# Weight-preparation pipeline of the first batch started two steps earlier, with its per-group work split in two on tiles of two jobs per group

A Trainium2 kernel in raw Bass, reviewed for correctness before it was run.

## The reference

~~~python
import numpy as np
import jax
import jax.numpy as jnp
def _softmax(x, axis=-1):
    return jax.nn.softmax(x, axis=axis)
def _gelu(x):
    return jax.nn.gelu(x, approximate=True)
def _silu(x):
    return jax.nn.silu(x)
def _sigmoid(x):
    return jax.nn.sigmoid(x)
def _layernorm(x, axis=-1, eps=1e-05):
    m = jnp.mean(x, axis=axis, keepdims=True)
    v = jnp.var(x, axis=axis, keepdims=True)
    return (x - m) / jnp.sqrt(v + eps)
def _scatter_add(tgt, idx, src, axis=0):
    return tgt.at[idx].add(src)
def _segment_sum(src, seg, n):
    return jax.ops.segment_sum(src, seg, n)
kernel_name = 'mk_xattn_ffn_d1_seqx_r2_16bc8c'
def setup_inputs(seed: int=0):
    np.random.seed(seed)
    _w = jnp.asarray
    def _rec_inputs():
        import jax
        import jax.numpy as jnp
        _rk = jax.random.key(seed)
        x = -0.0003929 + 0.9999 * jax.random.normal(jax.random.fold_in(_rk, 1), (4, 1024, 1024), jnp.float32)
        _lenS = 1024 - jax.random.randint(jax.random.fold_in(_rk, 7), (4,), 0, max(1, 1024 // 4) + 1, jnp.int32)
        _lenS2 = 1024 - jax.random.randint(jax.random.fold_in(_rk, 8), (4,), 0, max(1, 1024 // 4) + 1, jnp.int32)
        _ctx_2048P = jax.random.normal(jax.random.fold_in(_rk, 11), (4, 16, 1024), jnp.float32)
        _ctx_2048c = jax.random.dirichlet(jax.random.fold_in(_rk, 511), 0.3 * jnp.ones((16,), jnp.float32), (4, 1024))
        _ctx_2048t = jnp.einsum('bsk,bkd->bsd', _ctx_2048c, _ctx_2048P)
        _ctx_2048t = _ctx_2048t * jax.lax.rsqrt(jnp.mean(jnp.square(_ctx_2048t)) + 1e-12) * 0.953939
        ctx_2048 = 2.81802e-05 + 1.00001 * (_ctx_2048t + 0.3 * jax.random.normal(jax.random.fold_in(_rk, 611), (4, 1024, 1024), jnp.float32))
        return (x, ctx_2048)
    x, ctx_2048 = _rec_inputs()
    def _L0_xattn_setup():
        import jax, jax.numpy as jnp
        import numpy as np
        HIDDEN = 1024
        NUM_HEADS = 16
        HEAD_DIM = HIDDEN // NUM_HEADS
        CHUNK = 512
        SCALE = HEAD_DIM ** (-0.5)
        def _chunked_causal_attention(q, k, v):
            B, H, S, D = q.shape
            n_chunks = S // CHUNK
            kc = k.reshape(B, H, n_chunks, CHUNK, D).transpose(2, 0, 1, 3, 4)
            vc = v.reshape(B, H, n_chunks, CHUNK, D).transpose(2, 0, 1, 3, 4)
            j0s = jnp.arange(n_chunks) * CHUNK
            q_idx = jnp.arange(S)[:, None]
            k_off = jnp.arange(CHUNK)[None, :]
            out0 = jnp.zeros_like(q)
            m0 = jnp.full((B, H, S, 1), -jnp.inf, dtype=q.dtype)
            s0 = jnp.zeros((B, H, S, 1), dtype=q.dtype)
            def step(carry, inputs):
                out, m, s = carry
                kj, vj, j0 = inputs
                scores = jnp.einsum('bhqd,bhkd->bhqk', q, kj) * SCALE
                causal = j0 + k_off > q_idx
                scores = jnp.where(causal[None, None], -jnp.inf, scores)
                chunk_max = scores.max(axis=-1, keepdims=True)
                new_m = jnp.maximum(m, chunk_max)
                exp_old = jnp.exp(m - new_m)
                exp_c = jnp.exp(scores - new_m)
                new_s = s * exp_old + exp_c.sum(axis=-1, keepdims=True)
                out = out * (s / new_s) * exp_old + jnp.einsum('bhqk,bhkd->bhqd', exp_c / new_s, vj)
                return ((out, new_m, new_s), None)
            (out, _, _), _ = jax.lax.scan(step, (out0, m0, s0), (kc, vc, j0s))
            return out
        key = jax.random.key(seed)
        kq, kk, kv = jax.random.split(key, 3)
        B, S = (2, 2048)
        return {'query': jax.random.normal(kq, (B, S, HIDDEN), dtype=jnp.float32), 'key': jax.random.normal(kk, (B, S, HIDDEN), dtype=jnp.float32), 'value': jax.random.normal(kv, (B, S, HIDDEN), dtype=jnp.float32)}
    _L0_xattn_all = _L0_xattn_setup()
    _L0_xattn_in = {k: v for k, v in _L0_xattn_all.items() if k in ()}
    del _L0_xattn_all
    def _L0_ffn_setup():
        import jax, jax.numpy as jnp
        import numpy as np
        NBITS = 4
        OUT_F = 1024
        IN_F = 1024
        def _bit_ste(w, nbits):
            step = float(2 ** nbits - 1)
            w = jnp.clip(w, -1.0, 1.0)
            return jnp.round(jnp.abs(w) * step) / step * jnp.sign(w)
        key = jax.random.key(seed)
        ks = jax.random.split(key, 6)
        ex = np.arange(NBITS - 1, -1, -1)
        exps = jnp.asarray(2.0 ** ex / (2.0 ** NBITS - 1), dtype=jnp.float32)
        inp = {'input': jax.random.normal(ks[0], (8, 1024, IN_F), dtype=jnp.float32), 'pweight': jax.random.normal(ks[1], (OUT_F, IN_F, NBITS), dtype=jnp.float32), 'nweight': jax.random.normal(ks[2], (OUT_F, IN_F, NBITS), dtype=jnp.float32), 'exps': exps, 'bexps': exps, 'mask_weight': jnp.ones((NBITS,), dtype=jnp.float32), 'scale': jnp.array([0.05], dtype=jnp.float32), 'pbias': jax.random.uniform(ks[3], (OUT_F, NBITS), dtype=jnp.float32, minval=0.0, maxval=float(2 ** NBITS - 1)) // 1.0 % 2.0, 'nbias': jax.random.uniform(ks[4], (OUT_F, NBITS), dtype=jnp.float32, minval=0.0, maxval=float(2 ** NBITS - 1)) // 1.0 % 2.0, 'biasscale': jnp.array([0.05], dtype=jnp.float32)}
        return inp
    _L0_ffn_all = _L0_ffn_setup()
    _L0_ffn_in = {k: v for k, v in _L0_ffn_all.items() if k in ('pweight', 'nweight', 'exps', 'bexps', 'mask_weight', 'scale', 'pbias', 'nbias', 'biasscale')}
    del _L0_ffn_all
    return {'x': x, 'ctx_2048': ctx_2048, 'L0_ffn_pweight': _L0_ffn_in['pweight'], 'L0_ffn_nweight': _L0_ffn_in['nweight'], 'L0_ffn_exps': _L0_ffn_in['exps'], 'L0_ffn_bexps': _L0_ffn_in['bexps'], 'L0_ffn_mask_weight': _L0_ffn_in['mask_weight'], 'L0_ffn_scale': _L0_ffn_in['scale'], 'L0_ffn_pbias': _L0_ffn_in['pbias'], 'L0_ffn_nbias': _L0_ffn_in['nbias'], 'L0_ffn_biasscale': _L0_ffn_in['biasscale']}
def reference(x, ctx_2048, L0_ffn_pweight, L0_ffn_nweight, L0_ffn_exps, L0_ffn_bexps, L0_ffn_mask_weight, L0_ffn_scale, L0_ffn_pbias, L0_ffn_nbias, L0_ffn_biasscale):
    import jax
    import jax.numpy as jnp
    def _L0_xattn_ref(query, key, value):
        import jax, jax.numpy as jnp
        import numpy as np
        HIDDEN = 1024
        NUM_HEADS = 16
        HEAD_DIM = HIDDEN // NUM_HEADS
        CHUNK = 512
        SCALE = HEAD_DIM ** (-0.5)
        def _chunked_causal_attention(q, k, v):
            B, H, S, D = q.shape
            n_chunks = S // CHUNK
            kc = k.reshape(B, H, n_chunks, CHUNK, D).transpose(2, 0, 1, 3, 4)
            vc = v.reshape(B, H, n_chunks, CHUNK, D).transpose(2, 0, 1, 3, 4)
            j0s = jnp.arange(n_chunks) * CHUNK
            q_idx = jnp.arange(S)[:, None]
            k_off = jnp.arange(CHUNK)[None, :]
            out0 = jnp.zeros_like(q)
            m0 = jnp.full((B, H, S, 1), -jnp.inf, dtype=q.dtype)
            s0 = jnp.zeros((B, H, S, 1), dtype=q.dtype)
            def step(carry, inputs):
                out, m, s = carry
                kj, vj, j0 = inputs
                scores = jnp.einsum('bhqd,bhkd->bhqk', q, kj) * SCALE
                causal = j0 + k_off > q_idx
                scores = jnp.where(causal[None, None], -jnp.inf, scores)
                chunk_max = scores.max(axis=-1, keepdims=True)
                new_m = jnp.maximum(m, chunk_max)
                exp_old = jnp.exp(m - new_m)
                exp_c = jnp.exp(scores - new_m)
                new_s = s * exp_old + exp_c.sum(axis=-1, keepdims=True)
                out = out * (s / new_s) * exp_old + jnp.einsum('bhqk,bhkd->bhqd', exp_c / new_s, vj)
                return ((out, new_m, new_s), None)
            (out, _, _), _ = jax.lax.scan(step, (out0, m0, s0), (kc, vc, j0s))
            return out
        B, S, _ = query.shape
        q = query.reshape(B, S, NUM_HEADS, HEAD_DIM).transpose(0, 2, 1, 3)
        k = key.reshape(B, S, NUM_HEADS, HEAD_DIM).transpose(0, 2, 1, 3)
        v = value.reshape(B, S, NUM_HEADS, HEAD_DIM).transpose(0, 2, 1, 3)
        out = _chunked_causal_attention(q, k, v)
        return out.transpose(0, 2, 1, 3).reshape(B, S, HIDDEN)
    def _L0_ffn_ref(input, pweight, nweight, exps, bexps, mask_weight, scale, pbias, nbias, biasscale):
        import jax, jax.numpy as jnp
        import numpy as np
        NBITS = 4
        OUT_F = 1024
        IN_F = 1024
        def _bit_ste(w, nbits):
            step = float(2 ** nbits - 1)
            w = jnp.clip(w, -1.0, 1.0)
            return jnp.round(jnp.abs(w) * step) / step * jnp.sign(w)
        temp = 1.0
        mask = jax.nn.sigmoid(mask_weight)
        soft = jax.nn.sigmoid(temp * pweight) - jax.nn.sigmoid(temp * nweight)
        weight = jnp.einsum('oin,n->oi', soft, exps * mask) * scale[0]
        bias_raw = jnp.einsum('on,n->o', pbias - nbias, bexps)
        bias = _bit_ste(bias_raw, NBITS) * biasscale[0]
        return jnp.einsum('bsi,oi->bso', input, weight) + bias
    x = x + _L0_xattn_ref(_layernorm(x, axis=-1), ctx_2048, ctx_2048)
    x = x + _L0_ffn_ref(_layernorm(x, axis=-1), L0_ffn_pweight, L0_ffn_nweight, L0_ffn_exps, L0_ffn_bexps, L0_ffn_mask_weight, L0_ffn_scale, L0_ffn_pbias, L0_ffn_nbias, L0_ffn_biasscale)
    return x
_drawn_inputs = setup_inputs
def setup_inputs(seed=0):
    import zlib
    import numpy as np
    out = dict(_drawn_inputs(seed))
    spreads = {'L0_ffn_mask_weight': (1.0, 0.6)}
    factors = {'L0_ffn_bexps': 4.447, 'L0_ffn_pbias': 4.604, 'L0_ffn_nbias': 4.522}
    for name, (base, spread) in spreads.items():
        noise = np.random.default_rng([zlib.crc32(name.encode()), seed]).standard_normal(out[name].shape)
        drawn = base * np.exp(spread * noise) if base else spread * noise
        out[name] = jnp.asarray(drawn.astype(out[name].dtype))
    for name, factor in factors.items():
        out[name] = (out[name] * factor).astype(out[name].dtype)
    return out
~~~

## The kernel before

This version passed the check below.

Parts that the change does not touch are left out, as marked.

~~~python
import math
from contextlib import ExitStack
import concourse.bass as bass
from concourse import mybir
ALU = mybir.AluOpType
ACT = mybir.ActivationFunctionType
AX_X = mybir.AxisListType.X
F32 = mybir.dt.float32
F16 = mybir.dt.float16
BF16 = mybir.dt.bfloat16
P = 128
B, SEQ, DM = 4, 1024, 1024
NT = SEQ // P
H, D = 16, 64
KT_N = DM // P
NBITS = 4
EPS = 1e-5
SCALE = D ** -0.5
LAG = 5
GROUP = 4
P_SHIFT = 10 * math.log(2)
MASKED = -1e30
ROUND = 1.5 * 2 ** 23
HPJ = [4, 4, 2, 2, 1, 1, 1, 1]
JPG = [GROUP // h for h in HPJ]
JOBS = [H // h for h in HPJ]
JOB0 = [sum(JOBS[:i]) for i in range(NT + 1)]
HEAD_STRIDE = [128, 256, 512, 512, 1024, 1024, 1024, 1024]
def has_linear(b, i):
    return not (isinstance(b, int) and b == 0 and i < LAG)
def has_weights(b, i):
    return isinstance(b, int) and b == 0 and i < 4
def weight_tiles_after(i, g):
    k = 4 * i + g
    return ([(k - 3) // 2] if k % 2 and k >= 3 else []) + ([7] if k == 15 else [])
def looped(i):
    return max(3 * JPG[i], JOBS[i] - 2)
def uses_of(first):
    b = 0 if first else 1
    seq = []
    def scores_ahead(i, steps):
        return [("S", *ahead(i, q)) for q in steps if ahead(i, q)]
    for i in range(NT):
        seq += [("QT", i)] + scores_ahead(i, [1])
        for g in range(3):
            seq += [(name, i) for name in turns(b, i, g)]
            seq += scores_ahead(i, steps_of_group(i, g))
            seq += [("WT", o) for o in weight_tiles_after(i, g)] if has_weights(b, i) else []
        seq += [(name, i) for name in turns(b, i, 3)]
        seq += scores_ahead(i, range(3 * JPG[i] + 2, JOBS[i]))
        seq += [("S", NT, 0), ("S", NT, 1)] if i == NT - 1 else []
        seq += [("WT", o) for o in weight_tiles_after(i, 3)] if has_weights(b, i) else []
        seq += [("FFN", i)] if has_linear(b, i) else []
        seq += [("S", i + 1, 2)]
# ... lines 55 to 65 left out
USE_FIRST, USE_LATER = uses_of(True), uses_of(False)
USE_BASE = 6
USE_LATER_BASE = USE_BASE + len(USE_FIRST)
class Use:
    def __init__(self, const, run=0):
# ... lines 71 to 74 left out
        self.free = const - const % 2 + run
        self.wait_free = not (isinstance(run, int) and const + run < 2)
def use(b, *key):
    if key[:2] == ("S", 0) and key[2] < 3:
# ... lines 79 to 137 left out
def build(nc, x, ctx_in, pweight, nweight, exps, bexps, mask_weight, scale, pbias, nbias, biasscale, out):
# ... lines 139 to 141 left out
    WCH = 256
    NWCH = DM // WCH
    pw_t = pweight.rearrange("(o p) (c k) n -> o c p (k n)", p=P, k=WCH)
    nw_t = nweight.rearrange("(o p) (c k) n -> o c p (k n)", p=P, k=WCH)
    with ExitStack() as stack:
        def sb(name, shape, dt):
            return stack.enter_context(nc.sbuf_tensor(name, shape, dt))
        def sem(name):
            return stack.enter_context(nc.semaphore(name))
# ... lines 151 to 193 left out
        slot = stack.enter_context(nc.psum_tensor("slot", [P, 2, 1024], F32))
        ptb = stack.enter_context(nc.psum_tensor("ptb", [P, 2, 512], F32))
        oacc = stack.enter_context(nc.psum_tensor("oacc", [P, 8 * 2 * D], F32))
# ... lines 197 to 229 left out
        def dve_wait_apart(column, s, value):
            nc.vector.wait_ge(s, value)
            nc.vector.memset(gate[:, column:column + 1], 0.0)
        def pool_wait_apart(column, s, value):
            nc.gpsimd.wait_ge(s, value)
            nc.gpsimd.tensor_tensor(gate[:, column:column + 1], half_neg[:, :], half_neg[:, :], ALU.add)
        block = stack.enter_context(nc.Block())
        @block.sync
        def _(sp):
# ... lines 239 to 257 left out
            def load_w(n):
                if n >= 4:
                    sp.wait_ge(w_step, NBITS * (n - 3))
                sp.dma_start(pairs[n % 4][0], pw_t[n // NWCH, n % NWCH]).then_inc(w_in[n % 4], 16)
                sp.dma_start(pairs[n % 4][1], nw_t[n // NWCH, n % NWCH]).then_inc(w_in[n % 4], 16)
            for at, src in ((0, exps), (4, bexps), (8, mask_weight), (12, scale), (13, biasscale)):
                n = src.shape[0]
# ... lines 265 to 275 left out
            swap(Use(1), 0)
            keep_v(0, 0, None)
            def section(b, i):
                t = tile(b, i)
                load_x(b, i + 3, t + 3)
                load_c(b, i + 2, t + 2)
                if isinstance(b, int) and b == 0 and i == 4:
                    sp.wait_ge(w_step, NBITS * 32)
                if i < NT - 1:
                    keep_v(t + 1, i + 1, None)
                swap(use(b, "QT", i), i + 1)
                if i == NT - 1:
                    keep_v(t + 1, i + 1, b * JOB0[NT] + JOB0[NT])
                if has_weights(b, i):
                    for n in range(max(8 * i + 2, 4), min(8 * i + 10, 32)):
                        load_w(n)
                if has_linear(b, i):
                    store(use(b, "FFN", i), t - LAG, i - LAG)
            def store(u, t, k):
                sp.wait_ge(slot_released[u.slot], u.released)
                dst = out_t[t] if isinstance(t, int) else out_t[bass.ds(t, 1)].rearrange("a p d -> (a p) d")
                sp.dma_start(dst, xb[:, k % 2, :]).then_inc(out_done[k % 2], 16)
            batches(sp, section)
            for k in range(LAG):
# ... lines 300 to 304 left out
        def _(pe):
# ... lines 306 to 308 left out
            def scores(j):
                i = j.i
                take(j.use)
                for hh in range(j.heads):
                    h = j.head0 + hh
                    base = hh * HEAD_STRIDE[i]
                    for w in range((i + 4) // 4):
# ... lines 316 to 322 left out
                        if diagonal:
                            dst = slot[:, j.use.slot, base + i * P:base + (i + 1) * P]
                            last = pe.matmul(dst, idb[:, :], maskb[:, :], start=False, stop=True,
                                             skip_group_check=True)
                last.then_inc(slot_filled[j.use.slot], 2)
            def scores_of_new_tile(b, i, j):
                for name in ("QT", "KT"):
# ... lines 330 to 335 left out
            def transpose_p(j):
                pe.wait_ge(slot_released[j.use.slot], j.use.released)
                for c in range(j.chunks):
# ... lines 339 to 341 left out
                    for k in range(4 * c, min(4 * c + 4, j.blocks)):
                        last = pe.transpose(ptb[:, c, (k - 4 * c) * P:(k - 4 * c + 1) * P],
                                            p32[:, j.par, k * P:(k + 1) * P], id32[:, :])
                    last.then_inc(pt_filled[c], 1)
            def values(j, g):
                i = j.i
# ... lines 348 to 353 left out
                for hh in range(j.heads):
# ... lines 355 to 357 left out
                    for blk in range(i + 1):
# ... lines 359 to 362 left out
                        last = pe.matmul(oacc[:, bass.ds(at, D)], pt_lo[:, j.par, cols], v16[:, blk, h, 0:D],
                                         start=False, stop=blk == i, skip_group_check=True)
                last.then_inc(pv_done, 1)
            def turn(u, src):
                take(u)
                for k in range(16):
                    last = pe.transpose(slot16[:, u.slot, k, :], src(k), id16[:, :])
                last.then_inc(slot_filled[u.slot], 2)
            def turn_q(u, t):
                pe.wait_ge(q_lo, t + 1)
# ... lines 373 to 379 left out
            def linear(u, turned, yt, halves=(0, 1)):
# ... lines 381 to 385 left out
                for half in halves:
# ... lines 387 to 391 left out
                    if half == 0:
                        last.then_inc(linear_half, 1)
                if 1 in halves:
                    last.then_inc(slot_filled[u.slot], 2)
            pe.wait_ge(pool_const, 10)
            pe.wait_ge(bias_step, 18)
            for j in range(8):
                last = pe.matmul(slot[:, 0, j * P:(j + 1) * P], ones32[:, :], bdiag[:, j, :], start=True, stop=True)
            last.then_inc(slot_filled[0], 2)
            turn_q(Use(1), 0)
            turn_k(Use(2), 0, 0)
# ... lines 403 to 409 left out
            def section(b, i):
# ... lines 411 to 435 left out
                def turn_weights(g):
                    for o in weight_tiles_after(i, g) if has_weights(b, i) else ():
                        pe.wait_ge(w_lo, o + 1)
                        turn(use(b, "WT", o), lambda k: y16[:, k // KT_N, k % KT_N, :])
                def turn_k_y(names):
# ... lines 441 to 475 left out
        def _(act):
            def exponentials(j):
                act.wait_ge(mx_ready, j.number + 1)
                nc.scalar.activation(nb[:, j.par, 0:j.heads], mx[:, j.par, 0:j.heads], ACT.Copy, bias=P_SHIFT,
                                     scale=-SCALE).then_inc(nb_ready, 1)
                act.wait_ge(nb_ready, j.number + 1)
                for hh in range(j.heads):
                    base = hh * HEAD_STRIDE[j.i]
                    last = nc.scalar.activation(
                        p32[:, j.par, hh * j.keys:(hh + 1) * j.keys], slot[:, j.use.slot, base:base + j.keys],
                        ACT.Exp, bias=nb[:, j.par, hh:hh + 1], scale=SCALE,
                        accum_out=rowsum[:, j.i % 2, bass.ds(j.head0 + hh, 1)])
                last.then_inc(slot_released[j.use.slot], 2)
            def high_parts(j):
                if not (isinstance(j.number, int) and j.number < 2):
                    act.wait_ge(pv_done, j.number - 1)
                for c in range(j.chunks):
                    act.wait_ge(pt_filled[c], j.chunk_number(c) + 1)
                    n = (min(4 * c + 4, j.blocks) - 4 * c) * P
                    nc.scalar.copy(pt_hi[:, j.par, 512 * c:512 * c + n], ptb[:, c, 0:n]).then_inc(hi_ready[c], 1)
            def output(b, i, g, pv):
                gn = 4 * tile(b, i) + g
                if not (isinstance(gn, int) and gn == 0):
                    act.wait_ge(osb_added, gn)
                act.wait_ge(pv_done, pv)
                nc.scalar.copy(osb[:, :, :].rearrange("p k c -> p (k c)"),
                               oacc[:, bass.ds((g % 2) * GROUP * 2 * D, GROUP * 2 * D)]).then_inc(osb_ready, 1)
            def take_first_half(u, dst):
                act.wait_ge(slot_filled[u.slot], u.filled)
                nc.scalar.copy(dst, slot16[:, u.slot, 0:8, :]).then_inc(slot_released[u.slot], 1)
            def q_split(t, i, turned):
                act.wait_ge(q_norm, t + 1)
                if turned is not None:
                    act.wait_ge(slot_filled[turned.slot], turned.filled)
                nc.scalar.copy(q16[:, :, 0:D], norm32[:, :].rearrange("p (h d) -> p h d", d=D)).then_inc(q_hi, 1)
            def c_split(t, i, turned, n_in):
                act.wait_ge(c_in[i % 2], 16 * n_in)
                if turned is not None:
                    act.wait_ge(slot_filled[turned.slot], turned.filled)
                    act.wait_ge(v_in[i % 2], 16 * (n_in - 1))
                nc.scalar.copy(c16[:, i % 2, :, 0:D], cin[:, :].rearrange("p (h d) -> p h d", d=D)
                               ).then_inc(c_hi, 1)
            def y_split(t, turned):
                act.wait_ge(y_norm, t + 1)
                if turned is not None:
                    act.wait_ge(slot_filled[turned.slot], turned.filled)
                nc.scalar.copy(y16[:, 0, :, :], norm32[:, :].rearrange("p (k c) -> p k c", c=P)).then_inc(y_hi, 1)
            act.wait_ge(small_in, 16 * 7)
            nc.scalar.activation(coef, small[:, 8:12], ACT.Tanh, scale=0.5).then_inc(coef_tanh, 1)
            c_split(0, 0, None, 1)
            q_split(0, 0, None)
            act.wait_ge(slot_filled[0], Use(0).filled)
            nc.scalar.copy(bias_row[:, :].rearrange("p (q j) -> p j q", j=8)[:, 0:4, :],
                           slot[:, 0, 0:512].rearrange("p (j q) -> p j q", j=4)).then_inc(slot_released[0], 1)
            take_first_half(Use(1), qt[:, 0, 0:8, :])
            take_first_half(Use(2), kt16[:, 0, 0:8, :])
            c_split(1, 1, None, 1)
            q_split(1, 1, Use(1))
            exponentials(Job(0, 0, 0))
            exponentials(Job(0, 0, 1))
            high_parts(Job(0, 0, 0))
            exponentials(Job(0, 0, 2))
            def section(b, i):
                first = isinstance(b, int) and b == 0
                t = tile(b, i)
                jobs0 = b * JOB0[NT] + JOB0[i]
                def prepare():
                    if i > 0:
# ... lines 544 to 548 left out
                    if has_linear(b, i + 1):
                        y_split(t - LAG + 1, None if not has_linear(b, i) else use(b, "YT", i))
                def weights_high(o):
                    act.wait_ge(w_step, NBITS * NWCH * (o + 1))
                    if o > 0:
                        turned = use(0, "WT", o - 1)
                        act.wait_ge(slot_filled[turned.slot], turned.filled)
                    nc.scalar.copy(y16[:, 0, :, :], w32.rearrange("p (k c) -> p k c", c=P)).then_inc(w_hi, 1)
                def weights(g):
                    k = 4 * i + g
                    for n in (2 * k, 2 * k + 1):
                        act.wait_ge(w_in[n % 4], 32 * (n // 4 + 1))
                        for half in pairs[n % 4]:
                            last = nc.scalar.activation(half, half, ACT.Tanh, scale=0.5)
                        last.then_inc(th_ready, 1)
                    if k % 2 == 0 and k >= 2:
                        weights_high((k - 2) // 2)
                    for o in weight_tiles_after(i, g):
                        if o == 7:
                            weights_high(7)
                        take_first_half(use(b, "WT", o), wt[:, 0, :, o * P:(o + 1) * P])
                def step(j):
                    in_loop = not isinstance(j.g, int)
                    q = None if in_loop else JPG[i] * j.g + j.s
                    if in_loop or q < JOBS[i]:
                        high_parts(j)
# ... lines 575 to 578 left out
                        take_first_half(use(b, "KT", i), kt16[:, (i + 1) % NT, 0:8, :])
                    if "YT" in names:
                        take_first_half(use(b, "YT", i), yt[:, 0, :, :])
                high_parts(Job(b, i, 1))
                take_first_half(use(b, "QT", i), qt[:, (i + 1) % 2, 0:8, :])
                exponentials(job_ahead(b, i, 1))
                def body(g):
                    for s in range(2, JPG[i] + 2):
                        step(Job(b, i, s, g))
                    output(b, i, g, jobs0 + JPG[i] * (g + 1))
                    if has_weights(b, i):
                        weights(g)
                group_loop(act, b, i, body, lambda g: take_k_y(turns(b, i, g)))
                for q in range(3 * JPG[i] + 2, JOBS[i]):
                    step(Job(b, i, q))
                if i == NT - 1:
                    exponentials(next_job(b, i, 0))
                    exponentials(next_job(b, i, 1))
                prepare()
                if has_weights(b, i):
                    weights(3)
                output(b, i, 3, jobs0 + JOBS[i])
                high_parts(next_job(b, i, 0))
                exponentials(next_job(b, i, 2))
            batches(act, section)
            for k in range(LAG):
                take_first_half(end_turned(k), end_yt[k % 2][:, 0, :, :])
# ... lines 606 to 608 left out
        def _(dve):
            def maxima(j):
                dve.wait_ge(slot_filled[j.use.slot], j.use.filled)
                if not (isinstance(j.number, int) and j.number < 2):
                    dve.wait_ge(nb_ready, j.number - 1)
                src = slot[:, j.use.slot, :].rearrange("p (h c) -> p h c", c=HEAD_STRIDE[j.i])
                nc.vector.tensor_reduce(mx[:, j.par, 0:j.heads], src[:, 0:j.heads, 0:j.keys], AX_X, ALU.max
                                        ).then_inc(mx_ready, 1)
            def low_parts(j):
                for c in range(j.chunks):
                    dve.wait_ge(hi_ready[c], j.chunk_number(c) + 1)
                    n = (min(4 * c + 4, j.blocks) - 4 * c) * P
                    cols = slice(512 * c, 512 * c + n)
                    nc.vector.tensor_tensor(pt_lo[:, j.par, cols], ptb[:, c, 0:n], pt_hi[:, j.par, cols],
                                            ALU.subtract).then_inc(lo_ready[c], 1)
            def reciprocals(b, i, g, pv):
                gn = 4 * tile(b, i) + g
                if not (isinstance(gn, int) and gn == 0):
                    dve.wait_ge(att_ready, gn)
                dve.wait_ge(pv_done, pv)
                nc.vector.reciprocal(rinv[:, :], rowsum[:, i % 2, bass.ds(GROUP * g, GROUP)]).then_inc(rinv_ready, 1)
            def take_second_half(u, dst):
                dve.wait_ge(slot_filled[u.slot], u.filled)
                nc.vector.tensor_copy(dst, slot16[:, u.slot, 8:16, :]).then_inc(slot_released[u.slot], 1)
            def moments(k, t, src, s_stats, s_mv, s_rs):
                if not (isinstance(t, int) and t == 0):
                    dve.wait_ge(s_rs, 3 * t)
                for half in range(2):
                    nc.vector.bn_stats(stats[:, k, 6 * half:6 * half + 6], src[:, 512 * half:512 * half + 512]
                                       ).then_inc(s_stats, 1)
                dve_wait_apart(k, s_stats, 2 * t + 2)
                nc.vector.bn_aggr(mv[:, k, :], stats[:, k, :]).then_inc(s_mv, 1)
            def q_moments(t, i, n_in):
                dve.wait_ge(x_in[i % 4], 16 * n_in)
                moments(0, t, ring[:, i % NT, :], q_stats, q_mv, q_rs)
            def q_split(t):
                dve.wait_ge(q_hi, t + 1)
                nc.vector.tensor_tensor(q16[:, :, D:2 * D], norm32[:, :].rearrange("p (h d) -> p h d", d=D),
                                        q16[:, :, 0:D], ALU.subtract).then_inc(q_lo, 1)
            def c_split(t, i):
                dve.wait_ge(c_hi, t + 1)
                nc.vector.tensor_tensor(c16[:, i % 2, :, D:2 * D], cin[:, :].rearrange("p (h d) -> p h d", d=D),
                                        c16[:, i % 2, :, 0:D], ALU.subtract).then_inc(c_lo, 1)
            def y_moments(t, i):
                dve.wait_ge(x1_ready, 4 * t + 4)
                moments(1, t, ring[:, i % NT, :], y_stats, y_mv, y_rs)
            def y_split(t):
                dve.wait_ge(y_hi, t + 1)
                nc.vector.tensor_tensor(y16[:, 1, :, :], norm32[:, :].rearrange("p (k c) -> p k c", c=P),
                                        y16[:, 0, :, :], ALU.subtract).then_inc(y_lo, 1)
            def result(u, t, i, half):
                if half == 0:
                    dve.wait_ge(linear_half, t + 1)
                    dve.wait_ge(xb_ready, t + 1)
                else:
                    dve.wait_ge(slot_filled[u.slot], u.filled)
                cols = slice(512 * half, 512 * half + 512)
                ins = nc.vector.tensor_tensor(xb[:, i % 2, cols], slot[:, u.slot, cols], xb[:, i % 2, cols], ALU.add)
                if half == 1:
                    ins.then_inc(slot_released[u.slot], 2)
            steps = [0]
            def bias_link(ins):
                steps[0] += 1
                ins.then_inc(bias_step, 1)
                dve.wait_ge(bias_step, steps[0])
            dve.wait_ge(coef_tanh, 1)
            bias_link(nc.vector.tensor_scalar(coef, coef, 0.5, 0.5, ALU.mult, ALU.add))
            bias_link(nc.vector.tensor_tensor(coef, coef, small[:, 0:4], ALU.mult))
            bias_link(nc.vector.tensor_scalar(coef, coef, small[:, 12:13], 0.5, ALU.mult, ALU.mult))
            bias_link(nc.vector.tensor_tensor(bits[:, 0, :], bits[:, 0, :], bits[:, 1, :], ALU.subtract))
            bit = bits[:, 0, :].rearrange("p (j n) -> p j n", n=NBITS)
            bias_link(nc.vector.tensor_scalar(bvec[:, :], bit[:, :, 0], small[:, 4:5], None, ALU.mult))
            for n in range(1, NBITS):
                bias_link(nc.vector.scalar_tensor_tensor(bvec[:, :], bit[:, :, n], small[:, 4 + n:5 + n], bvec[:, :],
                                                         ALU.mult, ALU.add))
            levels = float(2 ** NBITS - 1)
            bias_link(nc.vector.tensor_scalar(bvec[:, :], bvec[:, :], 1.0, -1.0, ALU.min, ALU.max))
            bias_link(nc.vector.tensor_scalar(bvec[:, :], bvec[:, :], levels, ROUND, ALU.mult, ALU.add))
            bias_link(nc.vector.tensor_scalar(bvec[:, :], bvec[:, :], ROUND, 1.0 / levels, ALU.subtract, ALU.mult))
            bias_link(nc.vector.tensor_scalar(bvec[:, :], bvec[:, :], small[:, 13:14], None, ALU.mult))
            assert steps[0] == 12
            dve.wait_ge(pool_const, 10)
            for j in range(8):
                ins = nc.vector.tensor_scalar(bdiag[:, j, :], id32[:, :], bvec[:, j:j + 1], None, ALU.mult)
                if j >= 2:
                    ins.then_inc(bias_step, 1)
            dve.wait_ge(slot_filled[0], Use(0).filled)
            nc.vector.tensor_copy(bias_row[:, :].rearrange("p (q j) -> p j q", j=8)[:, 4:8, :],
                                  slot[:, 0, 512:1024].rearrange("p (j q) -> p j q", j=4)
                                  ).then_inc(slot_released[0], 1)
            q_moments(0, 0, 1)
            c_split(0, 0)
            q_split(0)
            take_second_half(Use(1), qt[:, 0, 8:16, :])
            take_second_half(Use(2), kt16[:, 0, 8:16, :])
            q_moments(1, 1, 1)
            c_split(1, 1)
            q_split(1)
            maxima(Job(0, 0, 0))
            q_moments(2, 2, 1)
            maxima(Job(0, 0, 1))
            maxima(Job(0, 0, 2))
            low_parts(Job(0, 0, 0))
            def section(b, i):
                t = tile(b, i)
                jobs0 = b * JOB0[NT] + JOB0[i]
                def prepare():
                    q_split(t + 2)
                    c_split(t + 2, i + 2)
                    q_moments(t + 3, i + 3, (i + 3) // 4 + 1 + 2 * b)
                    if has_linear(b, i + 1):
                        y_split(t - LAG + 1)
                def weights_sum(n):
                    c = n % NWCH
                    dst = w32[:, c * WCH:(c + 1) * WCH]
                    diff = pairs[n % 4][0].rearrange("p (k n) -> p k n", n=NBITS)
                    dve.wait_ge(d_ready, n + 1)
                    if c == 0 and n > 0:
                        dve.wait_ge(w_lo, n // NWCH)
                    nc.vector.tensor_scalar(dst, diff[:, :, 0], coef[:, 0:1], None, ALU.mult).then_inc(w_step, 1)
                    for k in range(1, NBITS):
                        dve.wait_ge(w_step, NBITS * n + k)
                        nc.vector.scalar_tensor_tensor(dst, diff[:, :, k], coef[:, k:k + 1], dst,
                                                       ALU.mult, ALU.add).then_inc(w_step, 1)
                def weights_low(o):
                    dve.wait_ge(w_hi, o + 1)
                    nc.vector.tensor_tensor(y16[:, 1, :, :], w32.rearrange("p (k c) -> p k c", c=P),
                                            y16[:, 0, :, :], ALU.subtract).then_inc(w_lo, 1)
                def weights(g):
                    k = 4 * i + g
                    if k % 2 and k >= 3:
                        weights_low((k - 3) // 2)
                    for n in (2 * k - 2, 2 * k - 1) if k else ():
                        weights_sum(n)
                    for o in weight_tiles_after(i, g):
                        if o == 7:
                            weights_sum(30)
                            weights_sum(31)
                            weights_low(7)
                        take_second_half(use(b, "WT", o), wt[:, 1, :, o * P:(o + 1) * P])
                def step(j):
                    in_loop = not isinstance(j.g, int)
                    q = None if in_loop else JPG[i] * j.g + j.s
                    late = JPG[i] == 1 and q + 2 == JOBS[i]
                    if late:
                        low_parts(j)
                    if job_ahead(b, i, j.s, j.g):
                        maxima(job_ahead(b, i, j.s, j.g))
                    if in_loop or q < JOBS[i] and not late:
                        low_parts(j)
                def ffn(half):
                    if has_linear(b, i):
                        result(use(b, "FFN", i), t - LAG, i - LAG, half)
                def take_k_y(names):
                    if "KT" in names:
                        take_second_half(use(b, "KT", i), kt16[:, (i + 1) % NT, 8:16, :])
                    if "YT" in names:
                        take_second_half(use(b, "YT", i), yt[:, 1, :, :])
                low_parts(Job(b, i, 1))
                take_second_half(use(b, "QT", i), qt[:, (i + 1) % 2, 8:16, :])
                maxima(job_ahead(b, i, 1))
                def body(g):
                    for s in range(2, JPG[i] + 2):
                        step(Job(b, i, s, g))
                    reciprocals(b, i, g, jobs0 + JPG[i] * (g + 1))
                    if has_weights(b, i):
                        weights(g)
                group_loop(dve, b, i, body, lambda g: take_k_y(turns(b, i, g)))
                for q in range(3 * JPG[i] + 2, JOBS[i]):
                    step(Job(b, i, q))
                if i == NT - 1:
                    maxima(next_job(b, i, 0))
                    maxima(next_job(b, i, 1))
                prepare()
                if has_weights(b, i):
                    weights(3)
                reciprocals(b, i, 3, jobs0 + JOBS[i])
                low_parts(next_job(b, i, 0))
# ... lines 787 to 805 left out
        def _(pool):
            def deviation(k, t, s_mv, s_rs):
                pool_wait_apart(2 + 3 * k, s_mv, t + 1)
                nc.gpsimd.tensor_scalar(rstd[:, k, 0:1], mv[:, k, 1:2], EPS, None, ALU.add).then_inc(s_rs, 1)
                pool.wait_ge(s_rs, 3 * t + 1)
                nc.gpsimd.tensor_tensor(rstd[:, k, 1:2], rstd[:, k, 0:1], half_neg[:, :], ALU.pow).then_inc(s_rs, 1)
                pool_wait_apart(3 + 3 * k, s_rs, 3 * t + 2)
                nc.gpsimd.tensor_scalar(rstd[:, k, 2:3], mv[:, k, 0:1], rstd[:, k, 1:2], -1.0, ALU.mult, ALU.mult
                                        ).then_inc(s_rs, 1)
            def normalise(k, t, src, last_reader, done):
                if last_reader is not None:
                    pool.wait_ge(*last_reader)
                pool_wait_apart(4 + 3 * k, (q_rs, y_rs)[k], 3 * t + 3)
                nc.gpsimd.tensor_scalar(norm32[:, :], src, rstd[:, k, 1:2], rstd[:, k, 2:3], ALU.mult, ALU.add
                                        ).then_inc(done, 1)
            def add_attention(b, i, g):
                gn = 4 * tile(b, i) + g
                pool.wait_ge(osb_ready, gn + 1)
                if not (isinstance(gn, int) and gn == 0):
                    pool.wait_ge(x1_ready, gn)
                nc.gpsimd.tensor_tensor(att[:, :, :], osb[:, :, 0:D], osb[:, :, D:2 * D], ALU.add).then_inc(osb_added, 1)
                pool.wait_ge(osb_added, gn + 1)
                pool.wait_ge(rinv_ready, gn + 1)
                nc.gpsimd.tensor_tensor(att[:, :, :], att[:, :, :], rinv[:, :].unsqueeze(2).to_broadcast([P, GROUP, D]),
                                        ALU.mult).then_inc(att_ready, 1)
                pool.wait_ge(att_ready, gn + 1)
                dst = ring[:, i % NT, bass.ds(GROUP * D * g, GROUP * D)]
                nc.gpsimd.tensor_tensor(dst, dst, att[:, :, :].rearrange("p h d -> p (h d)"), ALU.add
                                        ).then_inc(x1_ready, 1)
            def add_bias(t, i, n_out):
                if n_out is not None:
                    pool.wait_ge(out_done[i % 2], 16 * n_out)
                nc.gpsimd.tensor_tensor(xb[:, i % 2, :], ring[:, i % NT, :], bias_row[:, :], ALU.add
                                        ).then_inc(xb_ready, 1)
            nc.gpsimd.memset(id32[:, :], 0.0).then_inc(pool_const, 1)
            nc.gpsimd.memset(id16[:, :], 0.0).then_inc(pool_const, 1)
            nc.gpsimd.memset(idb[:, :], 0.0).then_inc(pool_const, 1)
            nc.gpsimd.memset(maskb[:, :], 0.0).then_inc(pool_const, 1)
            nc.gpsimd.memset(ones32[:, :], 1.0).then_inc(pool_const, 1)
            nc.gpsimd.memset(half_neg[:, :], -0.5).then_inc(pool_const, 1)
            pool.wait_ge(pool_const, 6)
            for m in (id32, id16, idb):
                nc.gpsimd.affine_select(out=m[:, :], in_=m[:, :], compare_op=ALU.not_equal, fill=1.0, base=0,
                                        pattern=[[-1, P]], channel_multiplier=1).then_inc(pool_const, 1)
            nc.gpsimd.affine_select(out=maskb[:, :], in_=maskb[:, :], compare_op=ALU.is_ge, fill=MASKED, base=0,
                                    pattern=[[-1, P]], channel_multiplier=1).then_inc(pool_const, 1)
            deviation(0, 0, q_mv, q_rs)
            normalise(0, 0, ring[:, 0, :], (slot_filled[0], Use(0).filled), q_norm)
            deviation(0, 1, q_mv, q_rs)
            normalise(0, 1, ring[:, 1, :], (q_lo, 1), q_norm)
            def section(b, i):
                t = tile(b, i)
                def prepare_moments():
                    deviation(0, t + 2, q_mv, q_rs)
                    if has_linear(b, i + 1):
                        deviation(1, t - LAG + 1, y_mv, y_rs)
                    normalise(0, t + 2, ring[:, (i + 2) % NT, :],
                              (y_lo, t - LAG + 1) if has_linear(b, i) else (q_lo, t + 2), q_norm)
                def prepare():
                    if has_linear(b, i + 1):
                        u = t - LAG + 1
                        normalise(1, u, ring[:, (i - LAG + 1) % NT, :], (q_lo, t + 3), y_norm)
                        add_bias(u, i - LAG + 1,
                                 4 * b + (i - LAG + 1) // 2 if has_linear(b, i - 1) else None)
                def weights(g):
                    for n in (8 * i + 2 * g, 8 * i + 2 * g + 1):
                        pool.wait_ge(th_ready, n + 1)
                        nc.gpsimd.tensor_tensor(pairs[n % 4][0], pairs[n % 4][0], pairs[n % 4][1], ALU.subtract
                                                ).then_inc(d_ready, 1)
                def body(g):
                    add_attention(b, i, g)
                    if has_weights(b, i):
                        weights(g)
                group_loop(pool, b, i, body, lambda g: prepare_moments() if g == 0 else None)
                prepare()
                if has_weights(b, i):
                    weights(3)
                add_attention(b, i, 3)
            batches(pool, section)
            for k in range(LAG - 1):
                t = B * NT - LAG + k + 1
                deviation(1, t, y_mv, y_rs)
                normalise(1, t, ring[:, t % NT, :], (y_lo, t), y_norm)
                add_bias(t, t, t // 2)
END_USE = USE_LATER_BASE + (B - 1) * len(USE_LATER)
def end_turned(k):
    return Use(END_USE + max(2 * k - 1, 0))
def end_linear(k):
    return Use(END_USE + min(2 * k + 2, 2 * LAG - 1))
_INS = ['x', 'ctx_2048', 'L0_ffn_pweight', 'L0_ffn_nweight', 'L0_ffn_exps', 'L0_ffn_bexps', 'L0_ffn_mask_weight',
        'L0_ffn_scale', 'L0_ffn_pbias', 'L0_ffn_nbias', 'L0_ffn_biasscale']
def kernel(**inputs):
# ... lines 898 to 902 left out
    for name in _INS:
        a = _np.ascontiguousarray(inputs[name])
        arrays[f"in_{name}_dram"] = a
        args.append(nc.dram_tensor(f"in_{name}_dram", a.shape, mybir.dt.from_np(a.dtype), kind="ExternalInput").ap())
    args.append(nc.dram_tensor("out_0_dram", (B, SEQ, DM), F32, kind="ExternalOutput").ap())
# ... lines 908 to 911 left out
~~~

## The change

The quantised FFN weight is built during the first four tiles of batch 0: chunks are loaded, passed through tanh, differenced, summed, split into fp16 parts and transposed. The change moves the first four chunks' tanh and difference, and the first two sums, into the prologue, where ScalarE, Pool and VectorE would otherwise wait. Every later step then runs two groups earlier, `weight_step` renumbers the weight tiles to match, and SP's range of chunk loads is shifted to match. On tiles with two jobs per group, `two_parts` places half of a step's weight work between the two jobs, so softmax work waits less behind it.

~~~diff
--- before.py
+++ after.py
@@ -25,15 +25,20 @@
 JPG = [GROUP // h for h in HPJ]
 JOBS = [H // h for h in HPJ]
 JOB0 = [sum(JOBS[:i]) for i in range(NT + 1)]
 HEAD_STRIDE = [128, 256, 512, 512, 1024, 1024, 1024, 1024]
+WEIGHT_STEPS = 16
 def has_linear(b, i):
     return not (isinstance(b, int) and b == 0 and i < LAG)
 def has_weights(b, i):
     return isinstance(b, int) and b == 0 and i < 4
+def weight_step(i, g):
+    return 4 * i + g + 2
 def weight_tiles_after(i, g):
-    k = 4 * i + g
-    return ([(k - 3) // 2] if k % 2 and k >= 3 else []) + ([7] if k == 15 else [])
+    k = weight_step(i, g)
+    return ([(k - 3) // 2] if k % 2 and 3 <= k < WEIGHT_STEPS else []) + ([7] if k == WEIGHT_STEPS - 1 else [])
+def two_parts(i, g):
+    return JPG[i] == 2 and g < 3 and weight_step(i, g) < WEIGHT_STEPS
 def looped(i):
     return max(3 * JPG[i], JOBS[i] - 2)
 def uses_of(first):
     b = 0 if first else 1
@@ -286,9 +291,9 @@
                 swap(use(b, "QT", i), i + 1)
                 if i == NT - 1:
                     keep_v(t + 1, i + 1, b * JOB0[NT] + JOB0[NT])
                 if has_weights(b, i):
-                    for n in range(max(8 * i + 2, 4), min(8 * i + 10, 32)):
+                    for n in range(8 * i + 6 if i else 4, min(8 * i + 14, 32)):
                         load_w(n)
                 if has_linear(b, i):
                     store(use(b, "FFN", i), t - LAG, i - LAG)
             def store(u, t, k):
@@ -519,19 +524,28 @@
                 act.wait_ge(y_norm, t + 1)
                 if turned is not None:
                     act.wait_ge(slot_filled[turned.slot], turned.filled)
                 nc.scalar.copy(y16[:, 0, :, :], norm32[:, :].rearrange("p (k c) -> p k c", c=P)).then_inc(y_hi, 1)
+            def chunk_tanh(n):
+                act.wait_ge(w_in[n % 4], 32 * (n // 4 + 1))
+                for half in pairs[n % 4]:
+                    last = nc.scalar.activation(half, half, ACT.Tanh, scale=0.5)
+                last.then_inc(th_ready, 1)
             act.wait_ge(small_in, 16 * 7)
             nc.scalar.activation(coef, small[:, 8:12], ACT.Tanh, scale=0.5).then_inc(coef_tanh, 1)
             c_split(0, 0, None, 1)
+            chunk_tanh(0)
+            chunk_tanh(1)
             q_split(0, 0, None)
             act.wait_ge(slot_filled[0], Use(0).filled)
             nc.scalar.copy(bias_row[:, :].rearrange("p (q j) -> p j q", j=8)[:, 0:4, :],
                            slot[:, 0, 0:512].rearrange("p (j q) -> p j q", j=4)).then_inc(slot_released[0], 1)
             take_first_half(Use(1), qt[:, 0, 0:8, :])
             take_first_half(Use(2), kt16[:, 0, 0:8, :])
             c_split(1, 1, None, 1)
+            chunk_tanh(2)
             q_split(1, 1, Use(1))
+            chunk_tanh(3)
             exponentials(Job(0, 0, 0))
             exponentials(Job(0, 0, 1))
             high_parts(Job(0, 0, 0))
             exponentials(Job(0, 0, 2))
@@ -554,15 +568,15 @@
                         turned = use(0, "WT", o - 1)
                         act.wait_ge(slot_filled[turned.slot], turned.filled)
                     nc.scalar.copy(y16[:, 0, :, :], w32.rearrange("p (k c) -> p k c", c=P)).then_inc(w_hi, 1)
                 def weights(g):
-                    k = 4 * i + g
-                    for n in (2 * k, 2 * k + 1):
-                        act.wait_ge(w_in[n % 4], 32 * (n // 4 + 1))
-                        for half in pairs[n % 4]:
-                            last = nc.scalar.activation(half, half, ACT.Tanh, scale=0.5)
-                        last.then_inc(th_ready, 1)
-                    if k % 2 == 0 and k >= 2:
+                    k = weight_step(i, g)
+                    if k >= WEIGHT_STEPS:
+                        return
+                    if not two_parts(i, g):
+                        chunk_tanh(2 * k)
+                    chunk_tanh(2 * k + 1)
+                    if k % 2 == 0:
                         weights_high((k - 2) // 2)
                     for o in weight_tiles_after(i, g):
                         if o == 7:
                             weights_high(7)
@@ -584,8 +598,10 @@
                 exponentials(job_ahead(b, i, 1))
                 def body(g):
                     for s in range(2, JPG[i] + 2):
                         step(Job(b, i, s, g))
+                        if s == 2 and has_weights(b, i) and two_parts(i, g):
+                            chunk_tanh(2 * weight_step(i, g))
                     output(b, i, g, jobs0 + JPG[i] * (g + 1))
                     if has_weights(b, i):
                         weights(g)
                 group_loop(act, b, i, body, lambda g: take_k_y(turns(b, i, g)))
@@ -665,8 +681,20 @@
                 cols = slice(512 * half, 512 * half + 512)
                 ins = nc.vector.tensor_tensor(xb[:, i % 2, cols], slot[:, u.slot, cols], xb[:, i % 2, cols], ALU.add)
                 if half == 1:
                     ins.then_inc(slot_released[u.slot], 2)
+            def weights_sum(n):
+                c = n % NWCH
+                dst = w32[:, c * WCH:(c + 1) * WCH]
+                diff = pairs[n % 4][0].rearrange("p (k n) -> p k n", n=NBITS)
+                dve.wait_ge(d_ready, n + 1)
+                if c == 0 and n > 0:
+                    dve.wait_ge(w_lo, n // NWCH)
+                nc.vector.tensor_scalar(dst, diff[:, :, 0], coef[:, 0:1], None, ALU.mult).then_inc(w_step, 1)
+                for k in range(1, NBITS):
+                    dve.wait_ge(w_step, NBITS * n + k)
+                    nc.vector.scalar_tensor_tensor(dst, diff[:, :, k], coef[:, k:k + 1], dst,
+                                                   ALU.mult, ALU.add).then_inc(w_step, 1)
             steps = [0]
             def bias_link(ins):
                 steps[0] += 1
                 ins.then_inc(bias_step, 1)
@@ -697,13 +725,15 @@
                                   slot[:, 0, 512:1024].rearrange("p (j q) -> p j q", j=4)
                                   ).then_inc(slot_released[0], 1)
             q_moments(0, 0, 1)
             c_split(0, 0)
+            weights_sum(0)
             q_split(0)
             take_second_half(Use(1), qt[:, 0, 8:16, :])
             take_second_half(Use(2), kt16[:, 0, 8:16, :])
             q_moments(1, 1, 1)
             c_split(1, 1)
+            weights_sum(1)
             q_split(1)
             maxima(Job(0, 0, 0))
             q_moments(2, 2, 1)
             maxima(Job(0, 0, 1))
@@ -717,30 +747,23 @@
                     c_split(t + 2, i + 2)
                     q_moments(t + 3, i + 3, (i + 3) // 4 + 1 + 2 * b)
                     if has_linear(b, i + 1):
                         y_split(t - LAG + 1)
-                def weights_sum(n):
-                    c = n % NWCH
-                    dst = w32[:, c * WCH:(c + 1) * WCH]
-                    diff = pairs[n % 4][0].rearrange("p (k n) -> p k n", n=NBITS)
-                    dve.wait_ge(d_ready, n + 1)
-                    if c == 0 and n > 0:
-                        dve.wait_ge(w_lo, n // NWCH)
-                    nc.vector.tensor_scalar(dst, diff[:, :, 0], coef[:, 0:1], None, ALU.mult).then_inc(w_step, 1)
-                    for k in range(1, NBITS):
-                        dve.wait_ge(w_step, NBITS * n + k)
-                        nc.vector.scalar_tensor_tensor(dst, diff[:, :, k], coef[:, k:k + 1], dst,
-                                                       ALU.mult, ALU.add).then_inc(w_step, 1)
                 def weights_low(o):
                     dve.wait_ge(w_hi, o + 1)
                     nc.vector.tensor_tensor(y16[:, 1, :, :], w32.rearrange("p (k c) -> p k c", c=P),
                                             y16[:, 0, :, :], ALU.subtract).then_inc(w_lo, 1)
+                def weights_low_and_sum(k):
+                    if k % 2:
+                        weights_low((k - 3) // 2)
+                    weights_sum(2 * k - 2)
                 def weights(g):
-                    k = 4 * i + g
-                    if k % 2 and k >= 3:
-                        weights_low((k - 3) // 2)
-                    for n in (2 * k - 2, 2 * k - 1) if k else ():
-                        weights_sum(n)
+                    k = weight_step(i, g)
+                    if k >= WEIGHT_STEPS:
+                        return
+                    if not two_parts(i, g):
+                        weights_low_and_sum(k)
+                    weights_sum(2 * k - 1)
                     for o in weight_tiles_after(i, g):
                         if o == 7:
                             weights_sum(30)
                             weights_sum(31)
@@ -769,8 +792,10 @@
                 maxima(job_ahead(b, i, 1))
                 def body(g):
                     for s in range(2, JPG[i] + 2):
                         step(Job(b, i, s, g))
+                        if s == 2 and has_weights(b, i) and two_parts(i, g):
+                            weights_low_and_sum(weight_step(i, g))
                     reciprocals(b, i, g, jobs0 + JPG[i] * (g + 1))
                     if has_weights(b, i):
                         weights(g)
                 group_loop(dve, b, i, body, lambda g: take_k_y(turns(b, i, g)))
@@ -836,8 +861,12 @@
                 if n_out is not None:
                     pool.wait_ge(out_done[i % 2], 16 * n_out)
                 nc.gpsimd.tensor_tensor(xb[:, i % 2, :], ring[:, i % NT, :], bias_row[:, :], ALU.add
                                         ).then_inc(xb_ready, 1)
+            def difference(n):
+                pool.wait_ge(th_ready, n + 1)
+                nc.gpsimd.tensor_tensor(pairs[n % 4][0], pairs[n % 4][0], pairs[n % 4][1], ALU.subtract
+                                        ).then_inc(d_ready, 1)
             nc.gpsimd.memset(id32[:, :], 0.0).then_inc(pool_const, 1)
             nc.gpsimd.memset(id16[:, :], 0.0).then_inc(pool_const, 1)
             nc.gpsimd.memset(idb[:, :], 0.0).then_inc(pool_const, 1)
             nc.gpsimd.memset(maskb[:, :], 0.0).then_inc(pool_const, 1)
@@ -848,12 +877,16 @@
                 nc.gpsimd.affine_select(out=m[:, :], in_=m[:, :], compare_op=ALU.not_equal, fill=1.0, base=0,
                                         pattern=[[-1, P]], channel_multiplier=1).then_inc(pool_const, 1)
             nc.gpsimd.affine_select(out=maskb[:, :], in_=maskb[:, :], compare_op=ALU.is_ge, fill=MASKED, base=0,
                                     pattern=[[-1, P]], channel_multiplier=1).then_inc(pool_const, 1)
+            difference(0)
             deviation(0, 0, q_mv, q_rs)
             normalise(0, 0, ring[:, 0, :], (slot_filled[0], Use(0).filled), q_norm)
+            difference(1)
             deviation(0, 1, q_mv, q_rs)
             normalise(0, 1, ring[:, 1, :], (q_lo, 1), q_norm)
+            difference(2)
+            difference(3)
             def section(b, i):
                 t = tile(b, i)
                 def prepare_moments():
                     deviation(0, t + 2, q_mv, q_rs)
@@ -866,17 +899,20 @@
                         u = t - LAG + 1
                         normalise(1, u, ring[:, (i - LAG + 1) % NT, :], (q_lo, t + 3), y_norm)
                         add_bias(u, i - LAG + 1,
                                  4 * b + (i - LAG + 1) // 2 if has_linear(b, i - 1) else None)
-                def weights(g):
-                    for n in (8 * i + 2 * g, 8 * i + 2 * g + 1):
-                        pool.wait_ge(th_ready, n + 1)
-                        nc.gpsimd.tensor_tensor(pairs[n % 4][0], pairs[n % 4][0], pairs[n % 4][1], ALU.subtract
-                                                ).then_inc(d_ready, 1)
                 def body(g):
+                    if has_weights(b, i) and two_parts(i, g):
+                        difference(2 * weight_step(i, g))
                     add_attention(b, i, g)
                     if has_weights(b, i):
                         weights(g)
+                def weights(g):
+                    k = weight_step(i, g)
+                    if k < WEIGHT_STEPS:
+                        if not two_parts(i, g):
+                            difference(2 * k)
+                        difference(2 * k + 1)
                 group_loop(pool, b, i, body, lambda g: prepare_moments() if g == 0 else None)
                 prepare()
                 if has_weights(b, i):
                     weights(3)
~~~

## The check

The check is the build for the chip, then a run in the instruction-level simulator with its race detector on. The run must end, and the outputs must be finite and agree with the reference within bounds. The ways it can end:

A. it passes
B. a data race: two accesses to the same memory (SBUF, PSUM or DRAM) that nothing orders, a PSUM bank conflict among them
C. a semaphore race: a wait that different increments can meet, or an increment or clear that is not ordered with a wait and can change what the wait sees
D. deadlock or hang: instructions wait on each other for ever, whether the build finds the cycle, the simulator stops, or the run times out
E. NaN or inf turns up in an output or on the way
F. wrong values: finite, but they differ from the reference by more than the check allows
G. a read of memory that was never written or still holds another tile's data, or an access out of bounds
H. the build refuses the kernel: no space, an operand or instruction that the hardware rules do not allow, or a check of the builder such as low-precision accumulation
I. the chip stops the program with an error

## The review, before the run

**Coverage.** `weight_step` runs from 2 to 17, and steps of 16 and above return early.
- Tanh and difference cover 0–3 in the prologue, then 2k and 2k+1 for k = 2..15, which is 4–31.
- Sums cover 0 and 1 in the prologue, then 2k-2 and 2k-1, which is 2–29, and 30 and 31 in the `o == 7` branch.
- `weights_high` gives o = 0..6 at even k = 2..14, and 7 at k = 15.
- `weight_tiles_after` gives 0 and 1 in tile 0, 2 and 3 in tile 1, 4 and 5 in tile 2, and 6 and 7 at (3,1). Step 17 is excluded by `k < WEIGHT_STEPS`.
- Loads are 4–13, 14–21, 22–29 and 30–31, with no gap or repeat.

**Pair buffers.** `load_w(n)` waits `w_step >= 4*(n-3)`, so sum n-4 is complete. VectorE waited `d_ready`, and Pool waited `th_ready`, so tanh and difference of the old chunk are ordered too. `w_in[n % 4]` is awaited at `32 * (n // 4 + 1)`. The next pair of DMAs on that semaphore is issued only after the old chunk is consumed, so partial counts cannot mix.

**Prologue cycles.** Pool's `difference(0)` needs ScalarE's `chunk_tanh(0)`, which follows only the `small_in` wait, the `coef` activation and `c_split(0, ...)`. VectorE reaches `c_split(0, 0)` without Pool beyond `pool_const`, and the constants precede `difference(0)`. `weights_sum(1)` needs `difference(1)`, which precedes `deviation(0, 1)`. ScalarE's `q_split(1, 1, Use(1))` needs `normalise(0, 1)`, which precedes `difference(2)`. `difference(3)` needs `chunk_tanh(3)`, directly after that `q_split`. No cycle.

**Steady state.** Tanh 2k needs sum 2k-4, made at step k-1. For `weights_high(0)` at (0,0), `w_step >= 16` comes from sums 2 and 3 in the same VectorE group, whose differences were made in the prologue. Load 13 waits for sum 9, made at (0,3), the same distance as load 9 behind sum 5 before.

**Split steps.** VectorE's first half needs `w_hi` and difference 2k-2 from step k-1. Its second half needs difference 2k-1, which Pool makes after the previous `add_attention`. Pool's early `difference(2k)` needs a tanh that ScalarE issues after its first job, before the output copy. ScalarE's second exponentials need maxima that VectorE issues after `weights_low_and_sum`, whose inputs all predate the group. The hand-overs (1,3) to (2,0), (2,2) to (2,3) and (2,3) to (3,0) also hold.

**Group (3,1), the densest place.** Tensor waits for `w_lo` 8. That leads through `weights_high(7)`, sum 31 and `difference(31)` to `add_attention(3,1)`. The latter needs the output copy and reciprocals, both gated on `pv_done` for the group. The earlier version already made this turn wait behind those reciprocals, so Tensor issues the values first.

**w32 and y16.** Sum 4o waits `w_lo`. VectorE's `weights_low` waits `w_hi`, so both readers of `w32` finish before it is overwritten. `weights_high` waits for the previous tile's transposes before rewriting `y16`. `weights_sum(0)` comes after VectorE's wait on `slot_filled[0]`, so even storage shared with `bdiag` would be ordered.

**PSUM slots.** `uses_of` and the engines share `weight_tiles_after`, and each takes WT after the group's scores. WT 6 and 7 get opposite slots, whose previous scores ScalarE has already released. Eight WT uses still precede tile 4, so later parity is unchanged. ScalarE and VectorE read different banks of a slot, as the PSUM page of the Trainium skill requires for simultaneous access.

**Tail and Python.** The weight work ends earlier than before, so SP's `w_step` wait at tile 4 and any storage reused later are no less ordered. Every new `two_parts` call is guarded by `has_weights` or sits in code run only under it. Pool's `body` uses `weights` before its definition but is called after it. No shape, dtype or arithmetic changes.

**Least trusted.** The left-out SP prologue that loads chunks 0–3: a wait there on something ScalarE does after `chunk_tanh(0)` would hang. Those loads precede `swap(Use(1), 0)`, and `load_w` itself adds no wait for n < 4. The storage behind `w32` is also out of sight.

Chances: A 88%, B 4%, C 1%, D 4%, E 0.5%, F 1%, G 0.5%, H 0.5%, I 0.5%.

Forecast: A.

## The result

The version passed the check.

## Which parts matter

Each of these was run through the same check:

- the change without its part at lines 701 to 732 (from `q_split(0)`) of the kernel before: deadlocked ("DeadlockException: Deadlock detected! / simulate(): machine quiescent with 19 timeline(s) still parked — deadlock: /   core 0 I-10337: parked on SemWait { wait: SyncWait { sync_type: semaphore, id: 110, ant_name: Some("w_in0"), wait_mode: sem_ge_imm, wait_value: Some(64), wait_reg: None }, receive_overhead_ns: 8 }")

## Why

**The two prologue sums.** The run with a part left out decides this place. The part around lines 701 to 732 adds the calls `weights_sum(0)` and `weights_sum(1)` and removes the inner copy of `weights_sum`. That copy has the same text as the one moved outward, so only the two calls are lost in effect.

Without them, VectorE's first sum is `weights_sum(2)` in group 0 of tile 0, since `weight_step(0, 0)` is 2 and `JPG[0]` is 1. Its `tensor_scalar` raises `w_step` to 1. The next line, `dve.wait_ge(w_step, NBITS * n + k)`, then asks for 4·2 + 1 = 9. VectorE alone raises `w_step`, and its next increment stands after that wait.

SP's first weight load in section 0 is `load_w(4)`, behind `sp.wait_ge(w_step, NBITS * (n - 3))`, which asks for 4. ScalarE comes to `chunk_tanh(4)` in the same group and waits for `w_in[0]` at 32 · (4 // 4 + 1) = 64. Those DMAs stand after SP's wait. The tool names the last link: `ant_name: Some("w_in0")`, `wait_value: Some(64)`. The first link is VectorE's missing eight increments, which is a reading of the code.

In the full version the prologue gives 8 increments, so `weights_sum(2)` moves from 8 to 9 and passes. `load_w(4)` finds its 4 already counted.

**Prologue order between ScalarE and Pool.** Pool runs `difference(0)`, then `normalise(0, 0, ...)`, which raises `q_norm`. ScalarE runs `chunk_tanh(0)` before `q_split(0, 0, None)`, which waits for `q_norm`. So Pool gets `th_ready` first. Had `chunk_tanh(0)` and `chunk_tanh(1)` both been put after that `q_split`, ScalarE would wait for a `normalise` behind Pool's `difference(0)`, and Pool would wait for a tanh behind ScalarE's `q_split`: a deadlock (not run).

**Operands of the early sums.** `weights_sum(0)` reads `coef`. VectorE has by then run the whole bias chain, where `bias_link` waits after each step, so `coef` is final. The `d_ready` wait orders Pool's difference before the read.

**Numbers of loads, tanh, differences and sums.** All waits use running counts, so order matters as well as coverage. ScalarE issues tanh 0–3, then 2k and 2k+1 for k = 2..15. Pool follows in the same order, and the sums reach 31 in the `o == 7` branch.

SP loads 4–13, 14–21, 22–29 and 30–31. With the old range, section 0 would stop at chunk 9, while ScalarE needs chunks 10 and 11 in group 3 of tile 0. Section 1 would have to supply them after its `swap`, whose waits are left out above. A hang is likely there (not run).

**Reuse of pairs and w32.** Load n waits until sum n-4 is complete, so no pair is overwritten before its last read. A sum with `c == 0 and n > 0` waits for `w_lo`, and `weights_low` waits for `w_hi`, so both readers of `w32` are finished.

**Split steps.** `two_parts` holds in tile 2 for groups 0–2 and in tile 3 for groups 0–1. VectorE's early half uses difference 2k-2, made one step before. Had it taken 2k instead, VectorE would wait for a tanh of the same step. Its place between the jobs would then decide whether the engines still make progress (not run).

**Not settled.** Only the prologue sums were tested by removal. The split, the new load range and the Pool order rest on the full pass and the count. The storage of `w32` and SP's first loads are left out above.

## On a chip

The pass shows order and values in the simulator; it does not show that the earlier start saves time on a chip, and no timing is printed. By the Trainium skill's page "GPSIMD Engine Reference", consecutive Pool instructions are not a barrier between its cores, but each `difference` reads and writes the same partitions, so each core stays on its own data there; this rests on that page and the code, not on a chip run.

## The review in hindsight

The forecast was right. The step that decided it was the coverage count, "Sums cover 0 and 1 in the prologue, then 2k-2 and 2k-1", together with "`load_w(n)` waits `w_step >= 4*(n-3)`". These are the counts that fail when the two prologue sums are taken out. The walk through "Prologue cycles" closed another place where a hang was near.

Two gaps are real. The review never checked that `coef` is final before the moved `weights_sum(0)`; the waits in `bias_link` show that it is. It also closed "(1,3) to (2,0), (2,2) to (2,3) and (2,3) to (3,0)" by assertion. For the first, `weights_high(4)` at step 10 needs `w_step` at 80, which is sum 19, issued by VectorE in that same group.

## What to carry to other kernels

When work is moved into a prologue and its waits use running counts, check that every skipped number is really done there: a missing step can make even the producer's own next wait unreachable, as the code shows for the run without the two sums, which deadlocked. Follow such a hang past the wait that the tool prints, since the parked `w_in0` wait was the last link and the missing increments lay on another engine. Renumber every engine that shares the count in the same change.
